# A change to a kernel

A Trainium2 kernel in raw Bass. Each change is traced through the code before it is run; then its result is given, and at the end why.

## The inputs

From the reference program:

~~~python
kernel_name = 'mk_macaron_d1_jaxref_r8_83ef56'
~~~

The reference program's inputs, by name, type and shape:

~~~text
L0_attn_x: float32 [8, 512, 128]
L0_attn_wq: float32 [128, 128]
L0_attn_bq: float32 [128]
L0_attn_wk: float32 [128, 128]
L0_attn_bk: float32 [128]
L0_attn_wv: float32 [128, 128]
L0_attn_bv: float32 [128]
L0_attn_wo: float32 [128, 128]
L0_attn_bo: float32 [128]
L0_attn_gamma: float32 [128]
L0_attn_beta: float32 [128]
L0_ffn_router_w: float32 [64, 128]
L0_ffn_w_gate: float32 [64, 128, 96]
L0_ffn_w_up: float32 [64, 128, 96]
L0_ffn_w_down: float32 [64, 96, 128]
L0_ffn_ws_gate_up: float32 [128, 192]
L0_ffn_ws_down: float32 [96, 128]
~~~

## The kernel

This version passes the check below. Parts that the changes do not touch are left out, as marked.

~~~python
from contextlib import ExitStack
import concourse.bass as bass
from concourse import mybir
F32 = mybir.dt.float32
BF16 = mybir.dt.bfloat16
U32 = mybir.dt.uint32
I32 = mybir.dt.int32
ALU = mybir.AluOpType
ACT = mybir.ActivationFunctionType
X = mybir.AxisListType.X
P = 128
def macaron_kernel(nc, x_in, wq, bq, wk, bk, wv, bv, wo, bo, gamma, beta,
                   router_w, w_gate, w_up, w_down, ws_gate_up, ws_down, out):
    B, S, D = x_in.shape
    T = B * S
    NT = T // P
    E, _, F = w_gate.shape
    K8, C = 8, 64
    NP2 = E // 2
    GT = 4
    NG = NT // GT
    NQ = E // 4
    XW = D + E
# ... lines 24 to 28 left out
    MR = P - 2
    BT = 4
    NB = T // BT
# ... lines 32 to 34 left out
    NPB = 8
    AW = 19072
    assert NH * HS == P and C * 2 == P and T % (P * GT) == 0
    x_rows = x_in.rearrange("b s d -> (b s) d")
    out_rows = out.rearrange("b s d -> (b s) d")
    xw_dram = [nc.dram_tensor(f"dispatch_rows{p}", [T, XW], F32, kind="Internal").ap() for p in range(2)]
    parts_dram = nc.dram_tensor("qk_parts", [4, NH, 2 * NPART, P, HS], BF16, kind="Internal").ap()
    ctx_dram = nc.dram_tensor("ctx", [4, P, 512], F32, kind="Internal").ap()
    acc_dram = [nc.dram_tensor(f"sums{p}", [T + 2 * P, D], F32, kind="Internal").ap() for p in range(2)]
    list_dram = [nc.dram_tensor(f"lists{p}", [E, C], F32, kind="Internal").ap() for p in range(2)]
    with ExitStack() as ctx:
# ... lines 46 to 49 left out
        def wait(eng, s, value):
            if isinstance(s, Event):
                s, value = s.sem, value + s.base
            if isinstance(value, int) and value <= 0:
                return
            eng.wait_ge(s, value)
# ... lines 56 to 74 left out
        x_sb = sb("x_sb", [P, NT, D])
        z_sb = sb("z_sb", [P, NT * D])
        xT_all = z_sb[:]
        wg_sb = sb("wg_sb", [P, E, F])
        wu_sb = sb("wu_sb", [P, E, F])
        wd_sb = sb("wd_sb", [F, E, D])
        wsgu_sb = sb("wsgu_sb", [P, 2 * F])
        wsd_sb = sb("wsd_sb", [F, D])
        rw_sb = sb("rw_sb", [E, D])
        rwT = sb("rwT", [P, E])
        ident = sb("ident", [P, P])
        identb = sb("identb", [P, P], BF16)
        weight_of = sb("weight_of", [P, P // BT], BF16)
# ... lines 88 to 91 left out
        sidx = sb("sidx", [P, NP2], U32)
        sums_sb = sb("sums_sb", [P, 4 * D])
        sum_r = [sums_sb[:, i * 2 * D:(i + 1) * 2 * D] for i in range(2)]
# ... lines 95 to 98 left out
        xn_sb = sb("xn_sb", [P, 2, GT, D])
# ... lines 100 to 108 left out
        xT_r = [carve(GT * P) for _ in range(2)]
        d_r = [carve(GT * E) for _ in range(2)]
        e_r = [carve(GT * E) for _ in range(2)]
        top_r = [carve(GT * K8) for _ in range(2)]
        w_r = [carve(GT * E) for _ in range(2)]
        m_r = [carve(GT) for _ in range(2)]
        den_r = [carve(GT) for _ in range(2)]
        lists = carve(2 * NT * E)
        key = lists[:, 0:NT * E // 2].bitcast(BF16)
        KT = lists[:, NT * E:NT * E + NB // 2]
        candidates = lists[0:E, NT * E // 2:NT * E // 2 + BT * C]
        small = lists[0:E, NT * E + NB // 2:NT * E + NB // 2 + (3 + BT) * C]
        block_top = small[:, 0:C]
        block_bits, block_key = [small[:, i * C:(i + 1) * C].bitcast(I32) for i in (1, 2)]
        block_bit = [small[:, (3 + b) * C:(4 + b) * C].bitcast(I32) for b in range(BT)]
        cand = carve(C)
        merged = carve(2 * C)
        slots = carve(C)
        kc = carve(NP2)
        tokf = carve(NP2)
        gidx = carve(NP2).bitcast(U32)
        NGB = 16
        gat = [carve(XW) for _ in range(NGB)]
        gT = [carve(2 * P) for _ in range(2)]
        sil = [carve(4 * C) for _ in range(2)]
        hid = [carve(4 * C) for _ in range(2)]
        y_r = [carve(2 * D) for _ in range(2)]
# ... lines 136 to 144 left out
        shs = [xT_r[0], xT_r[1]]
# ... lines 146 to 159 left out
        def heads(stack, rows, g):
            return stack[rows, g * 512:(g + 1) * 512]
        wqk_raw = sb("wqk_raw", [P, 2 * D])
        wqk_sb = sb("wqk_sb", [P, 2 * D])
        wv_sb = sb("wv_sb", [P, D])
        wo_sb = sb("wo_sb", [P, D])
        bqk_sb = sb("bqk_sb", [P, 2])
        bv_sb = sb("bv_sb", [P, 32])
        bo_sb = sb("bo_sb", [P, D])
        gamma_sb = sb("gamma_sb", [P, D])
        beta_sb = sb("beta_sb", [P, D])
        statz = sb("statz", [P, NT, 6])
        mvz = sb("mvz", [P, NT, 2])
        rstdz = sb("rstdz", [P, NT])
        negm = sb("negm", [P, NT])
        psum = ctx.enter_context(nc.psum_tensor("psum", [P, 8 * 512], F32))
        bank = [psum[:, i * 512:(i + 1) * 512] for i in range(8)]
        s_x = [sem(f"x_loaded{c}") for c in range(4)]
        s_wr = sem("router_loaded")
        s_wsh = sem("shared_loaded")
        s_wexp = sem("experts_loaded")
        s_cst = sem("constants_ready")
        s_cst1 = sem("constants_step")
        s_blk = sem("block_constants_ready")
        s_blk1 = sem("block_constants_step")
        s_rwp = sem("router_transposed")
        s_rws = sem("router_copied")
# ... lines 187 to 198 stand in the diff
            totals[f"xn_stored{i}"] = totals[f"weights_stored{i}"] = 16 * NG // 2
            totals[f"base_stored{i}"] = 16 * NG // 2
        for i in range(NQ // 2):
            totals[f"lists_loaded{i}"] = 16
        totals["lists_stored"] = 16
        totals["scattered"] = 16 * NP2
        for i in range(NGB):
            totals[f"gathered{i}"] = 16 * NP2 // NGB
        ffn_sems = {name: sem(name) for name in totals}
        class Event:
            def __init__(self, name, p):
                self.sem, self.base = ffn_sems[name], p * totals[name]
        class Ffn:
            def __init__(self, p):
                n = lambda s: Event(s, p)
                self.p = p
                self.stat, self.aggr, self.ve, self.rs = n("stats_done"), n("var_ready"), n("eps_added"), n("rstd_ready")
                self.xn, self.xtp, self.xts = n("xn_ready"), n("xT_in_psum"), n("xT_copied")
                self.lg, self.mx = n("logits_in_psum"), n("neg_max")
                self.top, self.rep, self.key = n("top8_found"), n("top8_marked"), n("keys_ready")
                self.ex, self.es, self.den, self.den2 = n("exp_ready"), n("masked_exp"), n("exp_sum"), n("exp_sum2")
                self.rden, self.w = n("exp_recip"), n("weights_ready")
                self.nb = n("neg_mean")
                self.xns = [n(f"xn_stored{i}") for i in range(2)]
                self.ws = [n(f"weights_stored{i}") for i in range(2)]
                self.ktp = n("keys_transposed")
                self.rnd = n("list_step")
                self.slp = n("slots_transposed")
                self.idx = n("indices_ready")
                self.shp, self.shs, self.shh = n("shared_up_in_psum"), n("shared_silu"), n("shared_hidden")
                self.shc = n("shared_up_copied")
# ... lines 230 to 236 stand in the diff
                self.sm, self.smc = n("sums_in_psum"), n("sums_copied")
                self.lst, self.lsd = n("slots_listed"), n("lists_stored")
                self.lrow = [n(f"lists_loaded{i}") for i in range(NQ // 2)]
                self.base = [n(f"base_stored{i}") for i in range(2)]
                self.sca = n("scattered")
        ffns = [Ffn(0), Ffn(1)]
        s_watt = sem("att_weights_loaded")
        s_wqk = sem("wqk_permuted")
        s_vini = sem("v_ring_filled")
        s_kini = sem("k_stacks_filled")
        s_vst = sem("v_ring_step")
        s_xl = [sem(f"x_reloaded{g}") for g in range(NG)]
        a_xc = sem("a_x_centered")
        a_stat, a_aggr, a_ve, a_rs = sem("a_stats"), sem("a_var"), sem("a_eps"), sem("a_rstd")
        a_xn = sem("a_xn_ready")
        a_zb = sem("a_residual_ready")
        a_xb = sem("a_x_plus_beta")
        a_use = sem("a_misc_written")
        a_read = sem("a_misc_read")
        a_part1, a_res1, a_part2, a_parts = sem("a_part1"), sem("a_rest1"), sem("a_part2"), sem("a_parts_ready")
        a_stk = [sem(f"a_stack_loaded{i}") for i in range(NBUF)]
        a_mrow = [sem(f"a_max_rows_loaded{i}") for i in range(NBUF)]
        a_S, a_mx = sem("a_scores_in_psum"), sem("a_max_ready")
        a_pst, a_cst = sem("a_parts_stored"), sem("a_ctx_stored")
        a_hi, a_hl = sem("a_max_high"), sem("a_max_split")
        a_ST, a_P, a_PV = sem("a_scoresT_in_psum"), sem("a_exp_ready"), sem("a_pv_done")
# ... lines 263 to 283 left out
        def _(sp):
# ... lines 285 to 288 left out
            sp.dma_start(wsgu_sb[:], ws_gate_up).then_inc(s_wsh, 16)
            sp.dma_start(wsd_sb[:], ws_down).then_inc(s_wsh, 16)
            def attention_weights():
                sp.dma_start(wv_sb[:], wv).then_inc(s_watt, 16)
                sp.dma_start(wo_sb[:], wo.rearrange("(j d) n -> d j n", d=HD)).then_inc(s_watt, 16)
                for i, (w, b) in enumerate(((wq, bq), (wk, bk))):
                    sp.dma_start(wqk_raw[:, i * D:(i + 1) * D], w).then_inc(s_watt, 16)
# ... lines 296 to 300 left out
                for t, b in ((bo_sb, bo), (gamma_sb, gamma), (beta_sb, beta)):
                    sp.dma_start(t[:], b.rearrange("(o c) -> o c", o=1).to_broadcast([P, D])).then_inc(s_watt, 16)
            def expert_weights(c):
                w, t = ((w_gate, wg_sb), (w_up, wu_sb), (w_down, wd_sb))[c // 8]
                part = slice(c % 8 * E // 8, (c % 8 + 1) * E // 8)
                sp.dma_start(t[:, part, :], w.rearrange("e k n -> k e n")[:, part, :]).then_inc(s_wexp, 16)
            def ffn(f):
                rows = xw_dram[f.p].rearrange("(i p) c -> p i c", p=P)
                def store_w(g, r):
                    wait(sp, f.w, g + 1)
                    sp.dma_start(rows[:, bass.ds(g * GT, GT), D:XW], w_r[r].rearrange("p (i e) -> p i e", i=GT))\
# ... lines 312 to 335 left out
                sp.dma_start(list_dram[f.p], slots[0:E, :]).then_inc(f.lsd.sem, 16)
                wait(sp, f.lsd, 16)
                for c in range(NQ // 2):
# ... lines 339 to 342 left out
                wait(sp, f.sca, 16 * NP2)
# ... lines 344 to 416 left out
        def _(pool):
            for i in range(2):
                pool.memset(again[i][:], 0.0).then_inc(s_again, 1)
            pool.memset(ident[:], 0.0).then_inc(s_cst1, 1)
            pool.memset(identb[:], 0.0).then_inc(s_cst1, 1)
            pool.wait_ge(s_cst1, 2)
            for t in (ident, identb):
# ... lines 424 to 426 left out
            pool.memset(weight_of[:], 0.0).then_inc(s_blk1, 1)
            for b in range(BT):
                pool.wait_ge(s_blk1, b + 1)
                pool.affine_select(out=weight_of[:], in_=weight_of[:], compare_op=ALU.not_equal, fill=float(2 ** b), base=-b,
                                   pattern=[[-BT, P // BT]], channel_multiplier=1).then_inc(s_blk1, 1)
            pool.wait_ge(s_blk1, BT + 1)
            for half in range(2):
                if half:
                    pool.wait_ge(s_blk, half)
                pool.iota(block_base[half * E:(half + 1) * E, :], pattern=[[-2 * (P // BT) << BT, NT // 2], [-1 << BT, P // BT]],
                          base=(NB - half * (P // BT)) << BT, channel_multiplier=0, **f32).then_inc(s_blk, 1)
# ... lines 438 to 440 left out
            def ffn(f):
# ... lines 442 to 447 left out
                def weights(g, r):
                    wait(pool, f.ws[r], 16 * ((g - r) // 2) if isinstance(g, int) else 8 * (g - r))
                    wait(pool, f.key, g + 1)
                    kk = key.rearrange("p (i e) -> p i e", e=E)[:, bass.ds(g * GT, GT), :]
# ... lines 452 to 455 left out
                    pool.tensor_tensor(w, w, den_r[r].unsqueeze(2).to_broadcast([P, GT, E]), ALU.mult).then_inc(f.w.sem, 1)
# ... lines 457 to 463 left out
                def shared_mul(g, r):
                    wait(pool, f.shx, g - 1)
                    wait(pool, f.shs, g + 1)
                    wait(pool, f.shc, g + 1)
                    wait(pool, f.sho, g - 1)
                    pool.tensor_tensor(shh[r][0:F, :], shs[r][0:F, :], shu[r][0:F, :], ALU.mult).then_inc(f.shh.sem, 1)
                def shared_add(g, r):
                    wait(pool, f.shh, g + 2 if not isinstance(g, int) or g + 2 < NG else NG)
                    wait(pool, f.shy, g + 1)
                    xs = x_sb[:, bass.ds(g * GT, GT), :]
                    pool.tensor_tensor(xs, xs, shy[r].rearrange("p (i d) -> p i d", i=GT), ALU.add).then_inc(f.shx.sem, 1)
                shared_mul(0, 0)
                shared_mul(1, 1)
                shared_add(0, 0)
                with pool.Fori(1, NG // 2) as i:
                    for r in range(2):
                        shared_mul(2 * i + r, r)
                        shared_add(2 * i + (r - 1), 1 - r)
                shared_add(NG - 1, 1)
                wait(pool, f.shx, NG)
                wait(pool, f.idx, 1)
                for r in range(2):
                    wait(pool, f.xns[r], 16 * (NG // 2))
                    wait(pool, f.ws[r], 16 * (NG // 2))
                    wait(pool, f.base[r], 16 * (NG // 2))
                def gather(k):
                    wait(pool, f.ys, 4 * ((k - NGB) // 2 + 1) if k >= NGB else 0)
# ... lines 491 to 503 stand in the diff
                    for j in range(2):
                        k = 2 * q + j
                        pool.indirect_dma_start(out=acc_dram[f.p], in_=sum_r[q % 2][:, j * D:(j + 1) * D], in_offset=None,
                                                out_offset=bass.IndirectOffsetOnAxis(ap=sidx[:, k:k + 1], axis=0),
                                                compute_op=ALU.add).then_inc(f.sca.sem, 16)
                if f.p == 1:
                    return
                clear_stacks()
                pool.wait_ge(s_watt, 16 * 13)
                for g in range(NG):
                    if g in (2, 4, 6):
                        center(g // 2 - 1, g // 2 - 1)
                    if g in (3, 5):
                        split(g // 2 - 1, g // 2 - 1)
            def clear_stacks():
                wait(pool, ffns[0].smc, NQ)
                for i in range(NBUF):
                    ins = pool.memset(q_st[i][:, :], 0.0)
                ins.then_inc(s_vini, 1)
                pool.memset(v_all, 0.0).then_inc(s_vst, 1)
                pool.wait_ge(s_vst, 1)
                pool.memset(v_all.rearrange("p (a c) -> p a c", c=32)[:, :, HD:2 * HD], 1.0).then_inc(s_vini, 1)
                pool.wait_ge(s_vini, 2)
            def center(t, r):
                xt = x_sb[:, bass.ds(t, 1), :].rearrange("p a d -> p (a d)")
                if isinstance(t, int) and t in (0, GT):
# ... lines 530 to 536 left out
                pool.tensor_tensor(xn_r[r % 2], xt, mv[:, bass.ds(t, 1), 0].to_broadcast([P, D]), ALU.subtract)\
                    .then_inc(a_xc, 1)
                pool.wait_ge(a_xc, t + 1)
                pool.tensor_tensor(xn_r[r % 2], xn_r[r % 2], rstd[:, bass.ds(t, 1)].to_broadcast([P, D]), ALU.mult)\
# ... lines 541 to 581 left out
        def _(dve):
# ... lines 583 to 596 left out
            def ffn(f):
# ... lines 598 to 602 left out
                def neg_max(g, r):
                    lg = bank[2 + r][:, 0:GT * E].rearrange("p (j e) -> p j e", j=GT)
                    wait(dve, f.lg, g + 1)
                    wait(dve, f.ex, g - 1)
                    dve.tensor_reduce(m_r[r], lg, X, ALU.max, negate=True).then_inc(f.mx.sem, 1)
                def top(g, r):
# ... lines 609 to 611 left out
                    kk = key.rearrange("p (i e) -> p i e", e=E)
                    wait(dve, f.ex, g + 1)
# ... lines 614 to 621 left out
                    dve.tensor_scalar(kk[:, g * GT:(g + 1) * GT, :], d, 1.5, None, ALU.is_gt).then_inc(f.key.sem, 1)
# ... lines 623 to 627 left out
                if f.p == 0:
# ... lines 629 to 635 left out
                    dve.tensor_copy(rwT[:], bank[7][:, 0:E]).then_inc(s_rws, 1)
# ... lines 637 to 640 left out
                for g in range(NG):
# ... lines 642 to 645 left out
                    neg_max(g, g % 2)
# ... lines 647 to 652 left out
                def link(ins):
                    step[0] += 1
                    ins.then_inc(f.rnd.sem, 1)
                    wait(dve, f.rnd, step[0])
                def top_list(dst, src, done=None):
                    for c in range(0, C, 8):
                        if done and c + 8 == C:
# ... lines 660 to 662 left out
                        if c + 8 < C:
                            link(dve.match_replace(src, dst[:, c:c + 8], src, 0.0))
                dve.wait_ge(s_blk, 2)
                wait(dve, f.ktp, 1)
# ... lines 667 to 669 left out
                link(dve.tensor_copy(merged[0:E, 0:C], cand[0:E, :]))
                link(dve.tensor_copy(merged[0:E, C:2 * C], cand[E:2 * E, :]))
                top_list(block_top, merged[0:E, :])
                link(dve.tensor_copy(block_bits, block_top))
                link(dve.tensor_scalar(block_key, block_bits, BT, BT.bit_length() - 1,
                                       ALU.logical_shift_right, ALU.logical_shift_left))
                for b in range(BT):
                    dve.tensor_scalar(block_bit[b], block_bits, b, 1, ALU.logical_shift_right, ALU.bitwise_and)\
                       .then_inc(f.rnd.sem, 1)
                step[0] += BT
                wait(dve, f.rnd, step[0])
                for b in range(BT):
                    dve.scalar_tensor_tensor(out=candidates[:, b * C:(b + 1) * C], in0=block_key, scalar=float(b),
                                             in1=block_bit[b], op0=ALU.subtract, op1=ALU.mult).then_inc(f.rnd.sem, 1)
                step[0] += BT
                wait(dve, f.rnd, step[0])
                top_list(slots[0:E, :], candidates, f.lst)
                wait(dve, f.slp, 1)
                both = bank[6][0:C, 0:E].rearrange("c (k two) -> c k two", two=2)
                link(dve.tensor_copy(kc[0:C, :], both[:, :, 0]))
                link(dve.tensor_copy(kc[C:P, :], both[:, :, 1]))
                link(dve.tensor_scalar(tokf, kc, -1.0, float(T), ALU.mult, ALU.add))
                dve.tensor_scalar(gidx, tokf, float(T - 1), None, ALU.min).then_inc(f.idx.sem, 1)
                def match(q):
                    r = q % 2
                    cols = list_row[:, q * 2 * P:(q + 1) * 2 * P]
                    wait(dve, f.lrow[q // 2], 16)
                    wait(dve, f.sm, q - 1)
                    dve.tensor_scalar(same[r][:, 0:P], cols[:, 0:P], kc[:, 2 * q:2 * q + 1], None, ALU.is_equal).then_inc(f.eq.sem, 1)
                    dve.tensor_scalar(same[r][:, P:3 * P], cols, kc[:, 2 * q + 1:2 * q + 2], None, ALU.is_equal).then_inc(f.eq.sem, 1)
                    wait(dve, f.eq, 2 * q + 2)
                    wait(dve, f.row, q - 1)
                    for rows, j, first, count in ((slice(C, P), 0, 0, C), (slice(0, C), 1, P, P), (slice(C, P), 1, P, P + C)):
                        dve.tensor_reduce(again[r][rows, j:j + 1], same[r][rows, first:first + count], X, ALU.max)\
                           .then_inc(f.dup.sem, 1)
                    wait(dve, f.dup, 3 * q + 3)
                    row, spared = row_f[r][:, 0:2], row_f[r][:, 2:4]
                    dve.scalar_tensor_tensor(out=row, in0=again[r][:], scalar=float(T), in1=tokf[:, 2 * q:2 * q + 2],
                                             op0=ALU.mult, op1=ALU.max).then_inc(f.rst.sem, 1)
                    wait(dve, f.rst, 2 * q + 1)
                    dve.scalar_tensor_tensor(out=spared, in0=row, scalar=float(T), in1=spare[:],
                                             op0=ALU.is_equal, op1=ALU.mult).then_inc(f.rst.sem, 1)
                    wait(dve, f.rst, 2 * q + 2)
                    dve.tensor_tensor(sidx[:, 2 * q:2 * q + 2], row, spared, ALU.add).then_inc(f.row.sem, 1)
# ... lines 714 to 727 stand in the diff
                match(1)
                for q in range(NP2 // 2):
                    r = q % 2
                    if q + 1 < NP2 // 2:
                        hidden(q + 1)
                    sum_copy(q)
                    if q + 2 < NQ:
                        match(q + 2)
                def next_stats(g):
                    dve.wait_ge(s_xl[g], 16)
                    for j in range(GT):
                        dve.bn_stats(stats[:, bass.ds(g * GT + j, 1), :].rearrange("p a c -> p (a c)"),
                                     x_sb[:, bass.ds(g * GT + j, 1), :].rearrange("p a d -> p (a d)")).then_inc(a_stat, 1)
                if f.p == 1:
                    return
                for i in range(NBUF):
                    if i == 2:
                        wait(dve, f.sca, 16 * NP2)
                    ins = dve.memset(k_st[i][:, :], -1.0)
                ins.then_inc(s_kini, 1)
                dve.wait_ge(s_watt, 16 * 13)
                for i in range(2):
                    dve.tensor_copy(wqk_sb[:, i * D:(i + 1) * D].rearrange("k (d j) -> k d j", d=HD),
                                    wqk_raw[:, i * D:(i + 1) * D].rearrange("k (j d) -> k d j", d=HD)).then_inc(s_wqk, 1)
                for g in range(NG):
                    next_stats(g)
# ... lines 754 to 829 left out
                                         op0=ALU.mult, op1=ALU.mult).then_inc(a_znm, 1)
                dve.wait_ge(a_xb, NT)
                for g in range(NG):
                    z = z_sb[:, g * GT * P:(g + 1) * GT * P].rearrange("p (i d) -> p i d", i=GT)
                    xs = x_sb[:, g * GT:(g + 1) * GT, :]
                    dve.wait_ge(a_fin1, g + 1)
                    dve.tensor_tensor(xs, xs, z, ALU.add).then_inc(a_fin, 1)
                    dve.wait_ge(a_fin, g + 1)
                    token_stats(ffns[1], g)
            ffn(ffns[0])
            attention()
            ffn(ffns[1])
        @block.scalar
        def _(act):
            def ffn(f):
                def normalise(g, r):
                    wait(act, f.nb, g + 1)
                    wait(act, f.xns[r], 16 * (g // 2))
                    wait(act, f.xtp, g - 1)
                    for j in range(GT):
                        t = g * GT + j
                        ins = act.activation(xn_sb[:, r, j, :], x_sb[:, t, :], ACT.Identity,
                                             scale=rstd[:, t:t + 1], bias=negm[:, t:t + 1])
                    ins.then_inc(f.xn.sem, 1)
                    wait(act, f.xn, g + 1)
                    act.dma_start(xw_dram[f.p].rearrange("(i p) c -> p i c", p=P)[:, g * GT:(g + 1) * GT, 0:D],
# ... lines 856 to 863 stand in the diff
                    wait(act, f.es, g - 1)
                    wait(act, f.rep, GT * (g - 1))
                    for j in range(GT):
                        ins = act.activation(e_r[r][:, j * E:(j + 1) * E], bank[2 + r][:, j * E:(j + 1) * E], ACT.Exp,
                                             bias=m_r[r][:, j:j + 1])
                    ins.then_inc(f.ex.sem, 1)
                normalise(0, 0)
                normalise(1, 1)
                transposed(0, 0)
                for g in range(NG):
                    if g + 2 < NG:
                        normalise(g + 2, g % 2)
                    if g + 1 < NG:
                        transposed(g + 1, (g + 1) % 2)
                    exps(g, g % 2)
                def shared_up(g, r):
                    wait(act, f.shp, g + 1)
                    wait(act, f.shh, g - 1)
                    act.activation(shs[r][0:F, :], bank[r][0:F, :], ACT.Silu).then_inc(f.shs.sem, 1)
                    act.activation(shu[r][0:F, :], bank[2 + r][0:F, :], ACT.Copy).then_inc(f.shc.sem, 1)
                def shared_out(g, r):
                    wait(act, f.sho, g + 1)
                    wait(act, f.shx, g - 1)
                    act.activation(shy[r], bank[4 + r][:], ACT.Copy, scale=0.5).then_inc(f.shy.sem, 1)
                shared_up(0, 0)
                shared_up(1, 1)
                shared_out(0, 0)
                with act.Fori(1, NG // 2) as i:
                    for r in range(2):
                        shared_up(2 * i + r, r)
                        shared_out(2 * i + (r - 1), 1 - r)
                shared_out(NG - 1, 1)
                def weigh(q):
                    r = q % 2
                    wait(act, f.y, q + 1)
                    wait(act, f.sm, q - 1)
                    for j in range(2):
                        k = 2 * q + j
# ... lines 902 to 920 stand in the diff
                    act.activation(xTt_r[r % 2], bank[7][:, 0:P], ACT.Copy).then_inc(a_read, 1)
                def qk_copy(t, r):
                    act.wait_ge(a_use, use("q", t) + 1)
                    wait(act, a_parts, t - 1)
                    for i in range(2):
                        ins = act.activation(qk_r[r % 2][:, i * P:(i + 1) * P], bank[7][:, i * P:(i + 1) * P],
                                             ACT.Identity, bias=bqk_sb[:, i:i + 1])
                    ins.then_inc(a_read, 1)
                def max_copy(t, r):
                    act.wait_ge(a_use, use("m", t) + 1)
                    if not isinstance(t, int) or t >= 2:
                        act.wait_ge(a_mrow[(r - 2) % NBUF], lap(t - 2, (r - 2) % NBUF, NBUF, 16))
                    act.activation(mT_r[r % 2], bank[7][0:32, 0:P // 2].bitcast(BF16), ACT.Copy).then_inc(a_read, 1)
                def ctx_copy(t, r):
                    act.wait_ge(a_PV, 4 * t + 4)
                    if not isinstance(t, int) or t >= 2:
                        act.wait_ge(a_cd[r % 2], lap(t - 2, r % 2, 2, 16 * 2))
                    act.activation(ctx_r[r % 2], bank[6][:, :], ACT.Copy).then_inc(a_cx, 1)
                def step(n, r, end=NT):
                    mid = not isinstance(n, int)
                    for tau in range(16):
                        kt, g = tau // 4, tau % 4
                        act.wait_ge(a_ST, 16 * n + (tau + 1))
                        if g == 0:
                            wait(act, a_PV, 4 * n + (kt - 1))
                        act.activation(p_r[tau % NPB], bank[4 + tau % 2][:, :], ACT.Exp, scale=SCALE).then_inc(a_P, 1)
# ... lines 947 to 949 left out
                            max_copy(n + 1, (r + 1) % NBUF)
                        if tau == 5 and (mid or n >= 1):
                            ctx_copy(n - 1, (r - 1) % NBUF)
                        if tau == 7 and (mid or n + 4 < end):
                            qk_copy(n + 4, r)
                for t in range(NBUF):
                    xT_copy(t, t)
                    qk_copy(t, t)
                max_copy(0, 0)
                for n in range(NBUF):
                    step(n, n)
                with act.Fori(1, NT // NBUF - 1) as i:
                    for r in range(NBUF):
                        step(NBUF * i + r, r)
                for n in range(NT - NBUF, NT):
                    step(n, n % NBUF)
                ctx_copy(NT - 1, (NT - 1) % NBUF)
                act.wait_ge(a_znm, 1)
                for t in range(NT):
                    z = z_sb[:, t * P:(t + 1) * P]
                    act.activation(z, z, ACT.Identity, scale=rstdz[:, t:t + 1], bias=negm[:, t:t + 1]).then_inc(a_zn, 1)
            ffn(ffns[0])
            attention()
            ffn(ffns[1])
        @block.tensor
        def _(pe):
# ... lines 976 to 990 stand in the diff
                if f.p == 0:
                    pe.wait_ge(s_rws, 1)
                for g in range(NG):
# ... lines 994 to 1007 stand in the diff
                              start=True, stop=True)
                    pe.matmul(bank[2 + r][0:F, :], wsgu_sb[:, F:2 * F], xT_all[:, bass.ds(g * (GT * P), GT * P)],
                              start=True, stop=True).then_inc(f.shp.sem, 1)
                def down(g, r):
                    wait(pe, f.shh, g + 1)
                    wait(pe, f.shy, g - 1)
                    for j in range(GT):
# ... lines 1015 to 1023 stand in the diff
                    down(2 * i - 1, 1)
                    up(2 * i + 1, 1)
                    down(2 * i, 0)
                down(NG - 1, 1)
                wait(pe, f.lst, 1)
                pe.transpose(bank[6][0:C, 0:E], slots[0:E, :], ident[0:E, 0:E]).then_inc(f.slp.sem, 1)
# ... lines 1030 to 1050 stand in the diff
                def sums(q):
                    r = q % 2
# ... lines 1053 to 1085 stand in the diff
            def attention():
                def misc(kind, t):
                    i = use(kind, t)
                    wait(pe, a_read, i)
                def xT(t, r):
                    pe.wait_ge(a_xn, t + 1)
                    misc("x", t)
                    pe.transpose(bank[7][:, 0:P], xn_r[r % 2], ident[:]).then_inc(a_use, 1)
                def qk(t, r):
                    misc("q", t)
                    for i in range(2):
                        ins = pe.matmul(bank[7][:, i * P:(i + 1) * P], wqk_sb[:, i * D:(i + 1) * D], xTt_r[r % 2],
                                        start=True, stop=True)
                    ins.then_inc(a_use, 1)
                def v(t, r):
                    misc("v", t)
                    for g in range(NH):
                        for jj in range(4):
                            ins = pe.matmul(bank[7][jj * 32:(jj + 1) * 32, g * 32:(g + 1) * 32],
                                            xTt_r[r % 2][:, g * HS:(g + 1) * HS],
                                            wv_sb[:].rearrange("e (k jj d) -> e jj k d", k=4, jj=4)[:, jj, :, :],
                                            start=True, stop=True, tile_position=(0, jj * 32))
                    ins.then_inc(a_use, 1)
                def maxT(t, r):
                    pe.wait_ge(a_hl, t + 1)
                    misc("m", t)
                    pe.transpose(bank[7][0:32, 0:P // 2].bitcast(BF16), mhl_r[r % 2], identb[:]).then_inc(a_use, 1)
                def proj(t, r):
                    pe.wait_ge(a_ct, t + 1)
                    misc("o", t)
                    pe.matmul(bank[7][:, 0:D], cT_r[r % 2], wo_sb[:], start=True, stop=True).then_inc(a_use, 1)
                def scores(t, r, tau):
# ... lines 1118 to 1122 left out
                    rows = slice(0, MR)
                    ins = pe.matmul(bank[tau % 4][:, :], heads(q_st[r], rows, g)[:, qt * P:(qt + 1) * P],
                                    heads(k_st[r], rows, g), start=True, stop=True)
                    if tau % 2:
                        ins.then_inc(a_S, 1)
                def scores_t(t, r, tau):
# ... lines 1129 to 1132 left out
                    rows = slice(0, P)
                    keys = heads(k_st[r], rows, g)[:, kt * P:(kt + 1) * P]
                    pe.matmul(bank[4 + tau % 2][:, :], keys, heads(q_st[r], rows, g), start=True, stop=True)\
                      .then_inc(a_ST, 1)
                def pv(t, r, kt):
# ... lines 1138 to 1141 left out
                    for g in range(NH):
                        ins = pe.matmul(bank[6][32 * g:32 * g + 32, :], v_r[r][:, g, kt, :], p_r[(4 * kt + g) % NPB],
                                        start=(kt == 0), stop=(kt == 3), tile_position=(0, 32 * g))
                    ins.then_inc(a_PV, 1)
# ... lines 1146 to 1167 left out
                wait(pe, ffns[0].smc, NQ)
# ... lines 1169 to 1212 left out
~~~

## The check

Each version is built for the chip and then run in the instruction-level simulator with its race detector on. The run must end, and the outputs must be finite and agree with the reference within bounds. A version can fail by a data race, a semaphore race, a deadlock, NaN or inf, wrong values, a read of memory that it has not written, or a refusal by the build. The simulator fills memory that was never written with NaN and refuses most reads of bytes that still belong to an earlier tile.

## Change 1, to the kernel above

~~~diff
--- before.py
+++ after.py
@@ -187,12 +187,12 @@
         s_again = sem("again_cleared")
         s_out = sem("out_stored")
         totals = dict(stats_done=NT, var_ready=NT, eps_added=NG, rstd_ready=NG,
-                      xn_ready=NG, xT_in_psum=NG, xT_copied=2 * NG, logits_in_psum=NG, neg_max=NG,
+                      xn_ready=NG, xT_in_psum=NG, xT_copied=NG, logits_in_psum=NG, neg_max=NG,
                       top8_found=NT, top8_marked=NT, keys_ready=NG, exp_ready=NG, masked_exp=NG, exp_sum=NG, exp_sum2=NG,
                       exp_recip=NG, weights_ready=NG, keys_transposed=1, list_step=61,
                       slots_transposed=1, indices_ready=1, shared_up_in_psum=NG, shared_up_copied=NG, shared_silu=NG, shared_hidden=NG,
                       shared_out_in_psum=NG, shared_out_copied=NG, shared_added=NG, neg_mean=NG, slotsT_in_psum=NP2 // 2, slotsT_copied=NP2 // 2,
-                      gate_up_in_psum=NP2 // 2, silu_ready=NP2 // 2, hidden_ready=NP2 // 2, y_in_psum=NP2 // 2,
+                      gate_in_psum=NP2 // 2, gate_up_in_psum=NP2 // 2, silu_ready=NP2 // 2, hidden_ready=NP2 // 2, y_in_psum=NP2 // 2,
                       y_weighted=2 * NP2, pairs_matched=2 * NQ, repeats_found=3 * NQ, rows_step=2 * NQ, rows_ready=NQ, sums_in_psum=NQ,
                       sums_copied=NQ, slots_listed=1)
         for i in range(2):
@@ -230,7 +230,7 @@
                 self.sho, self.shy, self.shx = n("shared_out_in_psum"), n("shared_out_copied"), n("shared_added")
                 self.gat = [n(f"gathered{i}") for i in range(NGB)]
                 self.gtp, self.gts = n("slotsT_in_psum"), n("slotsT_copied")
-                self.gu, self.sil, self.hid = n("gate_up_in_psum"), n("silu_ready"), n("hidden_ready")
+                self.ga, self.gu, self.sil, self.hid = n("gate_in_psum"), n("gate_up_in_psum"), n("silu_ready"), n("hidden_ready")
                 self.y, self.ys = n("y_in_psum"), n("y_weighted")
                 self.eq, self.dup = n("pairs_matched"), n("repeats_found")
                 self.rst, self.row = n("rows_step"), n("rows_ready")
@@ -491,13 +491,12 @@
                     pool.indirect_dma_start(out=gat[k % NGB], out_offset=None, in_=xw_dram[f.p],
                                             in_offset=bass.IndirectOffsetOnAxis(ap=gidx[:, k:k + 1], axis=0),
                                             ).then_inc(f.gat[k % NGB].sem, 16)
-                LEAD = 12
-                for k in range(LEAD):
+                ahead = lambda q: min(NP2, 12 + (5 * q + 2) // 3)
+                for k in range(ahead(0)):
                     gather(k)
                 for q in range(NQ):
-                    for k in (2 * q + LEAD, 2 * q + LEAD + 1):
-                        if k < NP2:
-                            gather(k)
+                    for k in range(ahead(q), ahead(q + 1)):
+                        gather(k)
                     wait(pool, f.row, q + 1)
                     wait(pool, f.smc, q + 1)
                     wait(pool, f.sca, 16 * 2 * q)
@@ -714,14 +713,15 @@
                 def hidden(q):
                     r = q % 2
                     wait(dve, f.sil, q + 1)
+                    wait(dve, f.gu, q + 1)
                     wait(dve, f.y, q - 1)
-                    dve.tensor_tensor(hid[r][0:F, :], sil[r][0:F, :], bank[2 + r][0:F, 4 * C:8 * C],
+                    dve.tensor_tensor(hid[r][0:F, :], sil[r][0:F, :], bank[4 + r][0:F, 0:4 * C],
                                       ALU.mult).then_inc(f.hid.sem, 1)
                 def sum_copy(q):
                     r = q % 2
                     wait(dve, f.sm, q + 1)
                     wait(dve, f.sca, 16 * 2 * (q - 1))
-                    dve.tensor_copy(sum_r[r], bank[6 + r][:, 0:2 * D]).then_inc(f.smc.sem, 1)
+                    dve.tensor_copy(sum_r[r], bank[6][:, 0:2 * D]).then_inc(f.smc.sem, 1)
                 dve.wait_ge(s_again, 2)
                 match(0)
                 hidden(0)
@@ -856,8 +856,6 @@
                                   xn_sb[:, r, :, :]).then_inc(f.xns[r].sem, 16)
                 def transposed(g, r):
                     wait(act, f.xtp, g + 1)
-                    wait(act, f.lg, g - 1)
-                    act.activation(xT_r[r], bank[r][:], ACT.Copy).then_inc(f.xts.sem, 1)
                     act.activation(xT_all[:, g * GT * P:(g + 1) * GT * P], bank[r][:], ACT.Copy).then_inc(f.xts.sem, 1)
                 def exps(g, r):
                     wait(act, f.mx, g + 1)
@@ -902,19 +900,27 @@
                         for half in range(2):
                             rows = slice(half * C, (half + 1) * C)
                             col = D + 2 * k + half
-                            act.activation(y_r[r][rows, j * D:(j + 1) * D], bank[4 + r][rows, j * D:(j + 1) * D], ACT.Copy,
+                            act.activation(y_r[r][rows, j * D:(j + 1) * D], bank[1][rows, j * D:(j + 1) * D], ACT.Copy,
                                            scale=gat[k % NGB][rows, col:col + 1]).then_inc(f.ys.sem, 1)
-                for q in range(NP2 // 2):
+                def slots_copy(q):
                     r = q % 2
                     wait(act, f.gtp, q + 1)
                     wait(act, f.gu, q - 1)
-                    act.activation(gT[r], bank[r][:, 0:2 * P], ACT.Copy).then_inc(f.gts.sem, 1)
-                    wait(act, f.gu, q + 1)
+                    act.activation(gT[r], bank[0][:, 0:2 * P], ACT.Copy).then_inc(f.gts.sem, 1)
+                def silu(q):
+                    r = q % 2
+                    wait(act, f.ga, q + 1)
                     wait(act, f.hid, q - 1)
                     act.activation(sil[r][0:F, :], bank[2 + r][0:F, 0:4 * C], ACT.Silu).then_inc(f.sil.sem, 1)
-                    if q:
-                        weigh(q - 1)
-                weigh(NQ - 1)
+                slots_copy(0)
+                silu(0)
+                slots_copy(1)
+                for q in range(NQ):
+                    if q + 1 < NQ:
+                        silu(q + 1)
+                    weigh(q)
+                    if q + 2 < NQ:
+                        slots_copy(q + 2)
             def attention():
                 def xT_copy(t, r):
                     act.wait_ge(a_use, use("x", t) + 1)
@@ -976,15 +982,16 @@
             def ffn(f):
                 def transposes(g, r):
                     wait(pe, f.xn, g + 1)
-                    wait(pe, f.xts, 2 * (g - 1))
+                    wait(pe, f.xts, g - 1)
                     for j in range(GT):
                         ins = pe.transpose(bank[r][:, j * P:(j + 1) * P], xn_sb[:, r, j, :], ident[:])
                     ins.then_inc(f.xtp.sem, 1)
                 def logits(g, r):
-                    wait(pe, f.xts, 2 * g + 1)
+                    wait(pe, f.xts, g + 1)
                     wait(pe, f.ex, g - 1)
                     for j in range(GT):
-                        ins = pe.matmul(bank[2 + r][:, j * E:(j + 1) * E], xT_r[r][:, j * P:(j + 1) * P], rwT[:],
+                        t = g * GT + j
+                        ins = pe.matmul(bank[2 + r][:, j * E:(j + 1) * E], xT_all[:, t * P:(t + 1) * P], rwT[:],
                                         start=True, stop=True)
                     ins.then_inc(f.lg.sem, 1)
                 transposes(0, 0)
@@ -994,14 +1001,6 @@
                     if g + 1 < NG:
                         transposes(g + 1, (g + 1) % 2)
                     logits(g, g % 2)
-                pe.wait_ge(s_blk1, BT + 1)
-                for u in range(NT // 2):
-                    if u % 4 == 0:
-                        wait(pe, f.key, (2 * u + 8) // GT)
-                    ins = pe.matmul(bank[7][:, u * (P // BT):(u + 1) * (P // BT)], key[:, u * P:(u + 1) * P], weight_of[:],
-                                    start=True, stop=True)
-                ins.then_inc(f.ktp.sem, 1)
-                pe.wait_ge(s_wsh, 32)
                 def up(g, r):
                     wait(pe, f.shc, g - 1)
                     pe.matmul(bank[r][0:F, :], wsgu_sb[:, 0:F], xT_all[:, bass.ds(g * (GT * P), GT * P)],
@@ -1015,9 +1014,18 @@
                         ins = pe.matmul(bank[4 + r][:, j * D:(j + 1) * D], shh[r][0:F, j * P:(j + 1) * P], wsd_sb[:],
                                         start=True, stop=True)
                     ins.then_inc(f.sho.sem, 1)
-                wait(pe, f.xts, 2 * NG)
+                pe.wait_ge(s_wsh, 32)
+                wait(pe, f.ex, NG - 1)
                 up(0, 0)
+                wait(pe, f.ex, NG)
                 up(1, 1)
+                pe.wait_ge(s_blk1, BT + 1)
+                for u in range(NT // 2):
+                    if u % 4 == 0:
+                        wait(pe, f.key, (2 * u + 8) // GT)
+                    ins = pe.matmul(bank[7][:, u * (P // BT):(u + 1) * (P // BT)], key[:, u * P:(u + 1) * P], weight_of[:],
+                                    start=True, stop=True)
+                ins.then_inc(f.ktp.sem, 1)
                 down(0, 0)
                 with pe.Fori(1, NG // 2) as i:
                     up(2 * i, 0)
@@ -1030,21 +1038,21 @@
                 pe.wait_ge(s_wexp, 16 * 24)
                 def slots_t(q):
                     r = q % 2
-                    wait(pe, f.gts, q - 1)
+                    wait(pe, f.gts, q)
                     for j in range(2):
                         k = 2 * q + j
                         wait(pe, f.gat[k % NGB], 16 * (k // NGB + 1))
-                        ins = pe.transpose(bank[r][:, j * P:(j + 1) * P], gat[k % NGB][:, 0:D], ident[:])
+                        ins = pe.transpose(bank[0][:, j * P:(j + 1) * P], gat[k % NGB][:, 0:D], ident[:])
                     ins.then_inc(f.gtp.sem, 1)
                 def down_e(q):
                     r = q % 2
                     wait(pe, f.hid, q + 1)
-                    wait(pe, f.ys, 4 * (q - 1))
+                    wait(pe, f.ys, 4 * q)
                     for j in range(2):
                         for half in range(2):
                             e = 4 * q + 2 * j + half
                             rows = slice(half * C, (half + 1) * C)
-                            ins = pe.matmul(bank[4 + r][rows, j * D:(j + 1) * D],
+                            ins = pe.matmul(bank[1][rows, j * D:(j + 1) * D],
                                             hid[r][0:F, (2 * j + half) * C:(2 * j + half + 1) * C], wd_sb[:, e, :],
                                             start=True, stop=True)
                     ins.then_inc(f.y.sem, 1)
@@ -1053,33 +1061,41 @@
                     a, b = same[r][:, 0:P], same[r][:, P:3 * P]
                     wait(pe, f.eq, 2 * q + 2)
                     wait(pe, f.ys, 4 * q + 4)
-                    wait(pe, f.smc, q - 1)
-                    pe.matmul(bank[6 + r][:, 0:D], a, y_r[r][:, 0:D], start=True, stop=False)
-                    pe.matmul(bank[6 + r][:, 0:D], b[:, 0:P], y_r[r][:, D:2 * D], start=False, stop=True)
-                    pe.matmul(bank[6 + r][:, D:2 * D], b[:, P:2 * P], y_r[r][:, D:2 * D], start=True, stop=True)\
+                    wait(pe, f.smc, q)
+                    pe.matmul(bank[6][:, 0:D], a, y_r[r][:, 0:D], start=True, stop=False)
+                    pe.matmul(bank[6][:, 0:D], b[:, 0:P], y_r[r][:, D:2 * D], start=False, stop=True)
+                    pe.matmul(bank[6][:, D:2 * D], b[:, P:2 * P], y_r[r][:, D:2 * D], start=True, stop=True)\
                       .then_inc(f.sm.sem, 1)
                 wait(pe, f.shc, NG)
                 wait(pe, f.shy, NG)
                 wait(pe, f.idx, 1)
-                slots_t(0)
-                for q in range(NP2 // 2):
+                def gate(q):
                     r = q % 2
                     wait(pe, f.gts, q + 1)
                     wait(pe, f.hid, q - 1)
-                    for w, off in ((wg_sb, 0), (wu_sb, 4 * C)):
-                        for m in range(4):
-                            ins = pe.matmul(bank[2 + r][0:F, off + m * C:off + (m + 1) * C], w[:, 4 * q + m, :],
-                                            gT[r][:, m * C:(m + 1) * C], start=True, stop=True)
+                    for m in range(4):
+                        ins = pe.matmul(bank[2 + r][0:F, m * C:(m + 1) * C], wg_sb[:, 4 * q + m, :],
+                                        gT[r][:, m * C:(m + 1) * C], start=True, stop=True)
+                    ins.then_inc(f.ga.sem, 1)
+                def up_e(q):
+                    r = q % 2
+                    for m in range(4):
+                        ins = pe.matmul(bank[4 + r][0:F, m * C:(m + 1) * C], wu_sb[:, 4 * q + m, :],
+                                        gT[r][:, m * C:(m + 1) * C], start=True, stop=True)
                     ins.then_inc(f.gu.sem, 1)
-                    if q + 1 < NP2 // 2:
-                        slots_t(q + 1)
-                    if q:
-                        down_e(q - 1)
-                    if q > 1:
-                        sums(q - 2)
-                down_e(NP2 // 2 - 1)
-                sums(NQ - 2)
-                sums(NQ - 1)
+                slots_t(0)
+                gate(0)
+                up_e(0)
+                slots_t(1)
+                for q in range(NQ):
+                    if q + 1 < NQ:
+                        gate(q + 1)
+                    down_e(q)
+                    if q + 1 < NQ:
+                        up_e(q + 1)
+                    if q + 2 < NQ:
+                        slots_t(q + 2)
+                    sums(q)
             pe.wait_ge(s_cst, 2)
             pe.wait_ge(s_wr, 16)
             pe.transpose(bank[7][:, 0:E], rw_sb[:], ident[0:E, 0:E]).then_inc(s_rwp, 1)
~~~

### Trace

1. The hunks in order.
- `totals`: `xT_copied` 2·NG → NG; new `gate_in_psum` = NP2//2; new `f.ga`.
- Pool: gather look-ahead `ahead(q)` replaces `LEAD`.
- DVE `hidden` reads `bank[4 + r]`, adds a wait on `f.gu`; `sum_copy` reads `bank[6]`.
- ACT `transposed` drops the `xT_r` copy and the `f.lg` wait.
- ACT `weigh` reads `bank[1]`; `slots_copy` reads `bank[0]`; `silu` waits on `f.ga`; new order.
- PE `transposes`/`logits`: new `f.xts` counts, logits read `xT_all`.
- PE key matmuls (bank 7) move after `up(1, 1)`; `wait(pe, f.xts, 2 * NG)` is replaced by `f.ex` waits.
- PE expert loop: banks 0 (slots), 2/3 (gate), 4/5 (up), 1 (down), 6 (sums); new order.

2. Sizes. `merged[0:E]` joins `cand[0:E]` and `cand[E:2 * E]`, so E ≤ 64; `gathered` totals 16·NP2/16 and `LEAD = 12` fit E = 64, NP2 = 32, NQ = 16. Bank 7 holds NT/2 · 32 columns = 512 for NT = 32, so NG = 8. `f.ga` gets one increment per `gate(q)`, 16 = NP2//2. `f.xts` now gets one per group, 8 = NG. Both totals agree.

3. Router phase. `transposes(g)` overwrites `bank[g%2]`, last read by `transposed(g-2)`, whose increment makes xts = g-1; the wait is `g - 1`. `logits(g)` reads `xT_all` group g after xts ≥ g+1, the increment of that very copy. The dropped `f.lg` wait guarded only `xT_r[r]`. `xT_r` stays as `shs`, written by Silu before Pool reads it (`f.shs`). In pass 1, `xT_all` = `z_sb` group g was read by the DVE add; the write follows `f.xtp` ← `f.xn` ← `f.nb` ← that group's statistics after `a_fin`, a chain the change leaves intact.

4. Early `up`. Does `up(0, 0)` clash in banks 0 and 2? Bank 2 was last read by `exps(6)` (ex = 7 = NG-1) and by `neg_max(6)`, which precedes it through `f.mx`. Bank 0 was last read by `transposed(6)`; `logits(7)` already waited xts ≥ 8, which also covers bank 1 and all of `xT_all`. `up(1, 1)` writes bank 3 after ex = 8. DVE `top` formerly had its key write done before `up` through the `f.key` wait; its printed lines wait on `f.ex` and use `d`, and lines 609–611 and 614–621 are left out, so whether it reads the logits bank is not visible.

5. Key matmuls later on PE. They wait on `f.key` up to (2·12+8)/4 = 8 and `s_blk1`; DVE's keys wait on `f.ex` and on nothing that PE's `up` raises, so no cycle. `down(0, 0)` follows and needs `f.shh` 1 from Pool, which needs ACT `shared_up(0)`, which needs `f.shp` 1, issued earlier. Bank 7's reader `rwT` copy is covered by `s_rws`. ACT's `shared_up` may now run before keys finish; it writes `shs` (= `xT_r`) and `shu`; the placement of `shu` is in left-out lines.

6. Bank 0. `slots_t(q)` waits gts ≥ q, the copy `slots_copy(q-1)`. `slots_t(0)` follows `f.shc` = NG; that Copy comes after the Silu reading bank 0/1 on ACT, as before. `slots_copy(q)` waits gtp q+1 and gu ≥ q-1, meaning `up_e(q-2)` and the earlier `gate(q-2)` have read `gT[r]`; the Trainium skill, TensorE: Matmul & The Clock Gate, states matmuls end in program order.

7. Banks 2/3. `gate(q)` waits hid ≥ q-1: `hidden(q-2)` done, which waited sil ≥ q-1, so `silu(q-2)` finished reading. `silu(q)` waits ga q+1 and hid q-1 for `sil[r]`.

8. Banks 4/5. `up_e(q)` has no wait of its own. Its `gT[r]` is covered by `gate(q)`'s gts q+1 earlier on PE; the old reader `hidden(q-2)` by the same function's hid ≥ q-1. For q = 0, 1, `f.shy` = NG closes the shared-path reads. `hidden(q)` waits gu q+1 before reading, and y ≥ q-1 for `hid[r]`. One PSUM input on DVE, 256 columns, legal.

9. Bank 1. `down_e(q)` waits ys ≥ 4q: all four `weigh(q-1)` reads. `weigh(q)` waits y q+1, incremented on the last matmul, and sm q-1 for `y_r[r]`. Each matmul has start and stop, so no open group.

10. Bank 6. `sums(q)` waits smc ≥ q, `sum_copy(q-1)`. The first group closes before the second `start=True`. The slot transpose in bank 6 was read by the `kc` copies, linked before `f.idx`, which PE waits on.

11. Deadlock by hand. PE: s0 g0 u0 s1 | g1 d0 u1 s2 sums0 | g2 d1 u2 s3 sums1 … ACT: sc0 silu0 sc1 | silu1 weigh0 sc2 | silu2 weigh1 sc3 … DVE: match0 hidden0 match1 | hidden1 sum_copy0 match2 | hidden2 sum_copy1 …
q = 0: g1 needs gts 2 (sc1, after s1). d0 needs hid 1. silu1 needs ga 2. weigh0 needs y 1. s2 needs gts 2, held. sums0 needs ys 4, eq 2. hidden1 needs sil 2, gu 2 (u1, before sums0). sum_copy0 needs sm 1.
q = 1: g2 needs gts 3 (sc2: gtp 3, gu 1) and hid 1. d1 needs hid 2, ys 4. weigh1 needs y 2. sums1 needs smc 1; sum_copy0 follows hidden1, done. hidden2 needs gu 3, issued before sums1.
q = 8: sum_copy8 needs sca 16·14, Pool iteration 6. q = 15: d15, sums15; weigh15 needs sm 14. Each wait is produced earlier.

12. Gathers. ahead(0..): 12, 14, 16, 17, 19, 21, 22, 24, 26, 27, 29, 31, 32. Ranges are contiguous and cover 0..31 once. PE trip q needs k ≤ 2q+5. In Pool trip q, the largest k is ahead(q+1)-1, waiting ys ≥ 4·((k-16)//2+1): trip 2, k = 16, weigh0; trip 4, k = 20, weigh2; trip 7, k = 25, weigh4; trip 10, k = 30, weigh7; trip 11, k = 31, weigh7. All are weigh(≤ q-2), already implied by smc ≥ q. Supply: Pool trip q starts after smc q and row q; PE trip j needs k = 2j+5 before sums(j). j = 11 needs 27, issued in Pool trip 9; j = 13 needs 31, trip 11, which needs sums(10). No cycle. `gat` reuse: weigh(j) follows the transpose of the same slot through y. Each `gathered` semaphore has one DMA in flight, since the second waits on ys. The scatter waits on `f.sca` are unchanged.

13. After the loop. `clear_stacks` and PE's attention wait smc = NQ, implying sums15, weigh15, hidden15 and all PE reads. In pass 1 the first transposes into banks 0/1 sit behind the attention chain, unchanged. The logits read the same values as before, so results are the same.

14. Weighing. No printed line shows a fault. The riskiest new access is `up_e(q)` into `bank[4 + r]` without its own wait, closed by `wait(pe, f.hid, q - 1)` in `gate(q)`; next is `up(0, 0)` into bank 2, closed by `wait(pe, f.ex, NG - 1)`. The remaining doubt is the left-out body of `top` and the placement of `shu`, which lost the implicit `f.key` ordering. The forecast is a pass.

Verdict before the run: it passes the check (chance of passing: 72 in 100).

### Result

The version passed the check. It also gave the right result on a Trainium2 chip.

## Why change 1 passed

A near version failed with a data race:

~~~text
PsumBankConflict: PSUM bank conflict (core 0): Activation READ(psum) and the earlier PE WRITE(psum) both use PSUM bank 2, partitions 0-31, and nothing orders them: the earlier instruction is PE instruction #140 and engine Activation is only synchronized with PE instructions through #136.
Prior Instruction I-6178 :  PE Matmult out=[dt.float32@psum_set+1472:[[4096, 96], [1, 64]]] in=[dt.float32@arena_set+10352:[[19072, 128], [1, 64]], dt.float32@wu_sb_set+288:[[6144, 128], [1, 96]]] start_tensor_calc=True stop_tensor_calc=True tile_size=(128, 128) tile_position=(0, 0)  update:S[gate_up_in_psum]++1
[cut]
~~~

From that version to this one (the hunks that bear on the fault; 5 others are left out):

~~~diff
--- before.py
+++ after.py
@@ -716,5 +716,5 @@
                     wait(dve, f.gu, q + 1)
                     wait(dve, f.y, q - 1)
-                    dve.tensor_tensor(hid[r][0:F, :], sil[r][0:F, :], bank[2 + r][0:F, 4 * C:8 * C],
+                    dve.tensor_tensor(hid[r][0:F, :], sil[r][0:F, :], bank[4 + r][0:F, 0:4 * C],
                                       ALU.mult).then_inc(f.hid.sem, 1)
                 def sum_copy(q):
@@ -1081,5 +1081,5 @@
                     r = q % 2
                     for m in range(4):
-                        ins = pe.matmul(bank[2 + r][0:F, (4 + m) * C:(5 + m) * C], wu_sb[:, 4 * q + m, :],
+                        ins = pe.matmul(bank[4 + r][0:F, m * C:(m + 1) * C], wu_sb[:, 4 * q + m, :],
                                         gT[r][:, m * C:(m + 1) * C], start=True, stop=True)
                     ins.then_inc(f.gu.sem, 1)
~~~

The change splits the expert gate and up matmuls and lets `silu(q)` start on `wait(act, f.ga, q + 1)`, when only the four gate matmuls are complete. PE can still be running `up_e(q)` at that moment. The rule is in the Trainium skill, PSUM — Partial Sum Buffer: two engines on one bank and quadrant at once collide even on disjoint columns, so PSUM is guarded by bank, not by address.

The near version kept the up output in `bank[2 + r][0:F, (4 + m) * C:(5 + m) * C]`, the bank Silu reads. Its message names I-6178, the `wu_sb` matmul that raises `gate_up_in_psum`. The offset 1472 = 2·512 + 7·64 is bank 2 with m = 3. Activation was synchronized only through PE #136, likely the last gate matmul, four before #140. The reader is likely `silu(0)`. The original kernel had the same layout but was protected by `wait(act, f.gu, q + 1)` before Silu.

This version writes `bank[4 + r][0:F, m * C:(m + 1) * C]`, which ACT does not read in the expert loop. DVE's `hidden` reads it only after `wait(dve, f.gu, q + 1)`. The previous read is closed by `wait(pe, f.hid, q - 1)` in `gate(q)`. No chip run of the near version is shown.

The trace in hindsight. Steps 7 and 8 decided it: gate output in banks 2/3, up output in banks 4/5, with `f.gu` and `f.hid` closing `up_e`. The trace never asked outright whether `silu(q)` shares a bank with the running `up_e(q)`. Step 12 holds but is terse: for trip 0 the counts are 0 and nothing is waited for, and trip 11's gather follows trip 10's `wait(pool, f.smc, q + 1)` = 11, so it needs `sum_copy(10)`, which itself follows `sums(10)`. Steps 3, 4 and 5 rested on left-out lines (the statistics chain, `top`, `shu`), and step 2 inferred sizes. The pass settles those doubts for this run.

To carry over. When a wait is moved earlier so that an engine reads part of a PSUM result while later matmuls still run, check that those matmuls write a different bank (or quadrant); disjoint columns of one bank still collide.
